# A change to a kernel

A Trainium2 kernel in Tile for eight cores. Each change is traced through the code before it is run; then its result is given, and at the end why.

## The inputs

From the reference program:

~~~python
kernel_name = 'mk_adaln_d1_jaxref_r8_d33931'
~~~

The reference program's inputs, by name, type and shape, before any split over the cores:

~~~text
L0_attn_x: bfloat16 [2, 1024, 256]
L0_attn_weight_qkv: bfloat16 [3072, 256]
L0_attn_weight_proj: bfloat16 [256, 2048]
L0_ffn_SU_ug: bfloat16 [256]
L0_ffn_SU_dp: bfloat16 [1024]
L0_ffn_Wscale_ug: bfloat16 [2048]
L0_ffn_Wscale_dp: bfloat16 [256]
L0_ffn_W_up: bfloat16 [1024, 256]
L0_ffn_W_gate: bfloat16 [1024, 256]
L0_ffn_W_down: bfloat16 [256, 1024]
L0_c: bfloat16 [2, 256]
L0_wmod: bfloat16 [256, 1536]
~~~

## The kernel

This version passes the check below.

~~~python
import contextlib
import numpy as np
import ml_dtypes
import concourse.bass as bass
from concourse import mybir
BF = mybir.dt.bfloat16
F32 = mybir.dt.float32
ALU = mybir.AluOpType
ACTF = mybir.ActivationFunctionType
G8 = [list(range(8))]
SCALE = 1.0 / float(np.sqrt(128.0))
def input_shard_spec():
    all8 = ("core_a", "core_b", "hbm")
    grp = ("core_b", "hbm")
    return {
        "L0_attn_x": ("core_a", None, None),
        "L0_c": ("core_a", None),
        "L0_attn_weight_qkv": (grp, None),
        "L0_attn_weight_proj": (None, grp),
        "L0_ffn_W_up": (all8, None),
        "L0_ffn_W_gate": (all8, None),
        "L0_ffn_W_down": (all8, None),
    }
def _hadamard(n):
    h = np.ones((1, 1), np.float32)
    while h.shape[0] < n:
        h = np.block([[h, h], [h, -h]])
    return h
def _consts():
    had = _hadamard(128)
    k = np.arange(128)
    mask = np.where(k[None, :] >= k[:, None], 3.0e38, 0.0).astype(np.float32)
    sel = np.zeros((128, 4, 128), np.float32)
    for r in range(8):
        for p in range(16):
            for blk in range(4):
                sel[r * 16 + p, blk, (r // 4) * 64 + blk * 16 + p] = 1.0
    return np.concatenate([mask, had, -had, sel.reshape(128, 512)], axis=1).astype(ml_dtypes.bfloat16)
def kernel(tc, ins, outs):
    nc = tc.nc
    out = outs[0]
    iddram = nc.inline_tensor(np.eye(128, dtype=np.float32).astype(ml_dtypes.bfloat16), name="kident")
    cdram = nc.inline_tensor(_consts(), name="kconsts")
    with contextlib.ExitStack() as es:
        cp = es.enter_context(tc.tile_pool(name="const", bufs=1))
        wk = es.enter_context(tc.tile_pool(name="work", bufs=2))
        wo = es.enter_context(tc.tile_pool(name="wo", bufs=3))
        pp = es.enter_context(tc.tile_pool(name="pp", bufs=6))
        psS = es.enter_context(tc.psum_pool(name="psS", bufs=2))
        psO = es.enter_context(tc.psum_pool(name="psO", bufs=4))
        psM = es.enter_context(tc.psum_pool(name="psM", bufs=2))
        es.enter_context(tc.manual_schedule())
        def mps(name="m", dt=F32, w=512):
            return psM.tile([128, w], dt, name=name, tag="m")
        def sps(name="s", dt=F32, w=512):
            return psS.tile([128, w], dt, name=name, tag="s")
        def ops(name="o", dt=F32, w=258):
            return psO.tile([128, w], dt, name=name, tag="o")
        xt = cp.tile([128, 8, 256], BF, name="xt")
        xr = ins["L0_attn_x"][0].rearrange("(t p) f -> p t f", p=128)
        cc2 = cp.tile([128, 2], BF, name="cc2")
        ident = cp.tile([128, 128], BF, name="ident")
        wm = cp.tile([128, 2, 1536], BF, name="wm")
        wmr = ins["L0_wmod"].rearrange("(t p) f -> p t f", p=128)
        wq = cp.tile([128, 6, 256], BF, name="wq")
        kc = cp.tile([128, 896], BF, name="kc")
        mask = kc[:, 0:128]
        had = kc[:, 128:256]
        nhad = kc[:, 256:384]
        sel = kc[:, 384:896].rearrange("p (b t) -> p b t", b=4)
        rows = cp.tile([14, 128], BF, name="rows")
        wug = cp.tile([128, 2, 256], BF, name="wug")
        wdn = cp.tile([32, 1024], BF, name="wdn")
        wp = cp.tile([128, 2, 512], BF, name="wp")
        nc.sync.dma_start(out=xt[:, 0:2, :], in_=xr[:, 0:2, :])
        nc.sync.dma_start(out=cc2[:], in_=ins["L0_c"][0].rearrange("(t p) -> p t", p=128))
        nc.sync.dma_start(out=xt[:, 2:4, :], in_=xr[:, 2:4, :])
        nc.sync.dma_start(out=ident[:], in_=iddram[:, :])
        nc.sync.dma_start(out=wq[:], in_=ins["L0_attn_weight_qkv"].rearrange("(t p) f -> p t f", p=128))
        nc.sync.dma_start(out=wm[:, :, 0:512], in_=wmr[:, :, 0:512])
        nc.sync.dma_start(out=xt[:, 4:8, :], in_=xr[:, 4:8, :])
        nc.sync.dma_start(out=kc[:], in_=cdram[:, :])
        nc.sync.dma_start(out=wm[:, :, 512:1536], in_=wmr[:, :, 512:1536])
        nc.sync.dma_start(out=rows[0:8, :], in_=ins["L0_ffn_SU_dp"].rearrange("(t f) -> t f", f=128))
        nc.sync.dma_start(out=rows[8:10, :], in_=ins["L0_ffn_SU_ug"].rearrange("(t f) -> t f", f=128))
        nc.sync.dma_start(out=rows[10:12, :], in_=ins["L0_ffn_Wscale_dp"].rearrange("(t f) -> t f", f=128))
        pid = nc.sync.partition_id()
        ws = ins["L0_ffn_Wscale_ug"].rearrange("(u t f) -> u t f", u=2, f=128)
        nc.sync.dma_start(out=rows[12:14, :], in_=ws[:, bass.ds(pid, 1), :].rearrange("u t f -> (u t) f"))
        nc.sync.dma_start(out=wp[:], in_=ins["L0_attn_weight_proj"].rearrange("(t p) f -> p t f", p=128))
        nc.sync.dma_start(out=wug[:, 0, :], in_=ins["L0_ffn_W_up"][:, :])
        nc.sync.dma_start(out=wug[:, 1, :], in_=ins["L0_ffn_W_gate"][:, :])
        nc.sync.dma_start(out=wdn[:], in_=ins["L0_ffn_W_down"][:, :])
        wrm = cp.tile([128, 512], BF, name="wrm")
        nc.vector.memset(wrm[:], 0.0)
        tl = cp.tile([128, 1], F32, name="tl")
        nc.scalar.activation(tl[:], wrm[:, 0:1], ACTF.Tanh)
        vS = cp.tile([128, 8, 130], BF, name="vS")
        nc.vector.memset(vS[:, :, 128:130], 1.0)
        wps = mps("warm")
        def warm(n, w=512):
            for _ in range(n):
                nc.tensor.matmul(wps[:, 0:w], lhsT=wrm[:, 0:128], rhs=wrm[:, 0:w], start=True, stop=True)
        warm(9)
        stats = cp.tile([128, 8, 6], F32, name="stats")
        mv = cp.tile([128, 8, 2], F32, name="mv")
        rstd = cp.tile([128, 8], F32, name="rstd")
        ve = cp.tile([128, 8], F32, name="ve")
        nhalf = cp.tile([128, 8], F32, name="nhalf")
        nc.gpsimd.memset(nhalf[:], -0.5)
        nmr = cp.tile([128, 8], F32, name="nmr")
        xn = cp.tile([128, 8, 256], BF, name="xn")
        hT = cp.tile([128, 2, 1024], BF, name="hT")
        qT = cp.tile([128, 8, 4, 128], BF, name="qT")
        kT = cp.tile([128, 1024], BF, name="kT")
        wqT = cp.tile([128, 2, 768], BF, name="wqT")
        modT = cp.tile([128, 12], F32, name="modT")
        g1a = cp.tile([128, 2], F32, name="g1a")
        def ln_stats(j, n=2):
            for t in range(2 * j, 2 * j + n):
                nc.vector.bn_stats(stats[:, t, :], xt[:, t, :])
            for t in range(2 * j, 2 * j + n):
                nc.vector.bn_aggr(mv[:, t, :], stats[:, t, :])
            s = slice(2 * j, 2 * j + n)
            nc.vector.tensor_scalar(ve[:, s], mv[:, s, 1], 1e-5, None, ALU.add)
            nc.gpsimd.tensor_tensor(rstd[:, s], ve[:, s], nhalf[:, s], ALU.pow)
        def norm_dve(t):
            nc.vector.tensor_scalar(xn[:, t, :], xt[:, t, :], mv[:, t, 0:1], rstd[:, t:t + 1], ALU.subtract, ALU.mult)
        def norm_act(t):
            nc.vector.scalar_tensor_tensor(nmr[:, t:t + 1], mv[:, t, 0:1], -1.0, rstd[:, t:t + 1], ALU.mult, ALU.mult)
            nc.scalar.activation(xn[:, t, :], xt[:, t, :], ACTF.Identity, scale=rstd[:, t:t + 1], bias=nmr[:, t:t + 1])
        def ln_transpose(j):
            p0 = ops("xT", BF, 256)
            p1 = ops("xT", BF, 256)
            for u in range(2):
                for f, ps in ((0, p0), (1, p1)):
                    nc.tensor.transpose(ps[:, u * 128:u * 128 + 128], xn[:, 2 * j + u, f * 128:f * 128 + 128], ident[:])
            nc.scalar.activation(hT[:, 0, j * 256:j * 256 + 256], p0[:], ACTF.Identity, scale=g1a[:, 0:1], bias=modT[:, 0:1])
            nc.vector.tensor_scalar(hT[:, 1, j * 256:j * 256 + 256], p1[:], g1a[:, 1:2], modT[:, 1:2], ALU.mult, ALU.add)
        def k_half(hf):
            tok = slice(hf * 512, hf * 512 + 512)
            ps = ops("k", F32, 512)
            for t in range(2):
                nc.tensor.matmul(ps[:], lhsT=wqT[:, t, 512:640], rhs=hT[:, t, tok], start=(t == 0), stop=(t == 1))
            nc.scalar.copy(kT[:, tok], ps[:])
        def q_half(hf, h):
            tok = slice(hf * 512, hf * 512 + 512)
            ps = ops("q", F32, 512)
            for t in range(2):
                nc.tensor.matmul(ps[:], lhsT=wqT[:, t, h * 128:h * 128 + 128], rhs=hT[:, t, tok], start=(t == 0), stop=(t == 1))
            dst = qT[:, 4 * hf:4 * hf + 4, h, :]
            src = ps[:].rearrange("p (b q) -> p b q", b=4)
            if hf == 0 or h != 3:
                nc.scalar.copy(dst, src)
            else:
                nc.vector.tensor_copy(dst, src)
        def v_half(hf):
            ps = ops("v", F32, 512)
            for m in range(4):
                for t in range(2):
                    nc.tensor.matmul(ps[:, m * 128:m * 128 + 128], lhsT=hT[:, t, hf * 512 + m * 128:hf * 512 + m * 128 + 128], rhs=wqT[:, t, 640:768], start=(t == 0), stop=(t == 1))
            nc.vector.tensor_copy(vS[:, 4 * hf:4 * hf + 4, 0:128], ps[:].rearrange("p (m d) -> p m d", m=4))
        ln_stats(0)
        ch = cp.tile([128, 2], F32, name="ch")
        nc.vector.tensor_scalar(ch[:], cc2[:], 0.5, None, ALU.mult)
        th = cp.tile([128, 2], F32, name="th")
        nc.scalar.activation(th[:], cc2[:], ACTF.Tanh, scale=0.5)
        scT = cp.tile([128, 2], BF, name="scT")
        nc.vector.scalar_tensor_tensor(scT[:], th[:], 1.0, ch[:], ALU.add, ALU.mult)
        ps = mps("mod1")
        ln_stats(1)
        pws = []
        for t in range(2):
            pw = sps("wt", BF, 768)
            for m in range(6):
                nc.tensor.transpose(pw[:, m * 128:m * 128 + 128], wq[:, m, t * 128:t * 128 + 128], ident[:])
            pws.append(pw)
        norm_act(1)
        norm_dve(0)
        nc.scalar.copy(wqT[:, 0, :], pws[0][:])
        nc.vector.tensor_copy(wqT[:, 1, :], pws[1][:])
        for o in range(4):
            for t in range(2):
                nc.tensor.matmul(ps[:, o:o + 1], lhsT=wm[:, t, o * 128:o * 128 + 128], rhs=scT[:, t:t + 1], start=(t == 0), stop=(t == 1))
        nc.vector.tensor_scalar(g1a[:], ps[:, 2:4], 1.0, None, ALU.add)
        nc.vector.tensor_copy(modT[:, 0:4], ps[:, 0:4])
        norm_dve(2)
        norm_dve(3)
        ln_transpose(0)
        warm(1)
        ln_transpose(1)
        warm(1)
        ln_stats(2)
        ln_stats(3)
        for t in range(4, 8):
            norm_dve(t)
        k_half(0)
        q_half(0, 0)
        q_half(0, 1)
        q_half(0, 2)
        q_half(0, 3)
        v_half(0)
        vec = cp.tile([128, 14], F32, name="vec")
        def t_vec():
            ps = mps("vt", BF, 16)
            nc.tensor.transpose(ps[:, 0:14], rows[:], ident[0:14, 0:14])
            nc.vector.tensor_copy(vec[:], ps[:, 0:14])
        def clamp_gate(dst, src, tmp):
            nc.gpsimd.tensor_scalar(tmp, src, 0.0, 2.0, ALU.is_ge, ALU.mult)
            nc.gpsimd.tensor_scalar(tmp, tmp, -1.0, None, ALU.add)
            nc.gpsimd.tensor_tensor(dst, src, tmp, ALU.mult)
            nc.gpsimd.tensor_scalar(dst, dst, 0.25, None, ALU.max)
            nc.gpsimd.tensor_tensor(dst, dst, tmp, ALU.mult)
        def diag(dst, col):
            nc.gpsimd.tensor_tensor(dst, ident[:], col.broadcast_to([128, 128]), ALU.mult)
        gate = cp.tile([128, 12], F32, name="gate")
        gtmp = cp.tile([128, 12], F32, name="gtmp")
        dga = cp.tile([128, 2, 128], BF, name="dga")
        pay = cp.tile([128, 784], BF, name="pay")
        nc.vector.memset(pay[:, 780:784], 0.0)
        def t_mod():
            ps = mps("mod2")
            for o in range(4, 12):
                for t in range(2):
                    nc.tensor.matmul(ps[:, o:o + 1], lhsT=wm[:, t, o * 128:o * 128 + 128], rhs=scT[:, t:t + 1], start=(t == 0), stop=(t == 1))
            nc.vector.tensor_copy(modT[:, 4:12], ps[:, 4:12])
            clamp_gate(gate[:, 4:12], modT[:, 4:12], gtmp[:, 4:12])
            for t in range(2):
                diag(dga[:, t, :], gate[:, 4 + t:5 + t])
        def t_payx():
            gw = wk.tile([128, 6], F32, name="gw")
            nc.gpsimd.tensor_scalar(gw[:, 0:2], modT[:, 8:10], 1.0, None, ALU.add)
            nc.gpsimd.tensor_copy(gw[:, 2:4], modT[:, 6:8])
            nc.gpsimd.tensor_tensor(gw[:, 4:6], gate[:, 10:12], vec[:, 10:12], ALU.mult)
            nc.gpsimd.tensor_copy(pay[:, 768:774], gw[:])
            nc.gpsimd.tensor_tensor(pay[:, 774:780], gw[:], pay[:, 768:774], ALU.subtract)
        wpT = cp.tile([128, 4, 256], BF, name="wpT")
        def t_wp(pr):
            ps = mps("wpt")
            for h in range(2):
                for t in range(2):
                    nc.tensor.matmul(ps[:, h * 256 + t * 128:h * 256 + t * 128 + 128], lhsT=wp[:, t, (2 * pr + h) * 128:(2 * pr + h) * 128 + 128], rhs=dga[:, t, :], start=True, stop=True)
            nc.scalar.copy(wpT[:, 2 * pr:2 * pr + 2, :], ps[:].rearrange("p (h f) -> p h f", h=2))
        dg = cp.tile([128, 2, 128], BF, name="dg")
        wt1 = cp.tile([128, 2, 256], BF, name="wt1")
        wd1 = cp.tile([128, 256], BF, name="wd1")
        bt = [cp.tile([128, 8, 32], F32, name="bt%d" % s) for s in range(4)]
        wall = cp.tile([128, 8, 784], BF, name="wall")
        def t_dg():
            for u in range(2):
                diag(dg[:, u, :], vec[:, 12 + u:13 + u])
        def t_wt1():
            ps = mps("wt1p")
            for t in range(2):
                for u in range(2):
                    nc.tensor.matmul(ps[:, t * 256 + u * 128:t * 256 + u * 128 + 128], lhsT=wug[:, u, t * 128:t * 128 + 128], rhs=dg[:, u, :], start=True, stop=True)
            nc.scalar.copy(wt1[:], ps[:].rearrange("p (t f) -> p t f", t=2))
        def t_wdt():
            ps = mps("wdt", BF, 256)
            for b in range(8):
                nc.tensor.transpose(ps[:, b * 32:b * 32 + 32], wdn[:, b * 128:b * 128 + 128], ident[0:32, 0:32])
            nc.vector.tensor_copy(wd1[:], ps[:])
        def t_wh():
            ps = mps("wh")
            for a in range(2):
                for t in range(2):
                    nc.tensor.matmul(ps[:, a * 256:a * 256 + 256], lhsT=(nhad if a == 1 and t == 1 else had), rhs=wt1[:, t, :], start=(t == 0), stop=(t == 1))
            for a in range(2):
                nc.vector.tensor_scalar(pay[:, a * 256:a * 256 + 256], ps[:, a * 256:a * 256 + 256], vec[:, 8 + a:9 + a], 1.0 / 16.0, ALU.mult, ALU.mult)
        def t_wdh():
            ps = mps("wdh", F32, 256)
            nc.tensor.matmul(ps[:], lhsT=had, rhs=wd1[:], start=True, stop=True)
            nc.vector.tensor_scalar(bt[0][:].rearrange("p b o -> p (b o)"), ps[:], 1.0 / 32.0, None, ALU.mult)
            for s in range(3):
                src = bt[s][:].rearrange("p (a c d) o -> p c a (d o)", c=2, d=1 << s)
                dst = bt[s + 1][:].rearrange("p (a c d) o -> p c a (d o)", c=2, d=1 << s)
                nc.gpsimd.tensor_tensor(dst[:, 0], src[:, 0], src[:, 1], ALU.add)
                nc.gpsimd.tensor_tensor(dst[:, 1], src[:, 0], src[:, 1], ALU.subtract)
            nc.gpsimd.tensor_tensor(pay[:, 512:768].rearrange("p (b o) -> p b o", b=8), bt[3][:], vec[:, 0:8].unsqueeze(2).broadcast_to([128, 8, 32]), ALU.mult)
        def exch(dst, src, **pat):
            with tc.collective(replica_groups=G8, shared_outs=[dst], sems=1) as cc:
                (recv,) = cc.sems
                inc = cc.remote_dma_broadcast_einops(dst, src, remote_sem=recv, **pat)
                cc.wait_inc(recv, inc, acquire=[dst])
        def t_wgather():
            exch(wall[:], pay[:], repeat="R p f -> S p R f")
        GB = cp.tile([128, 256], F32, name="GB")
        gcol = cp.tile([128, 2, 4, 64], BF, name="gcol")
        mx = cp.tile([128, 2, 4], F32, name="mx")
        def t_gcol():
            nc.vector.tensor_tensor(mx[:], wall[:, 0:8:4, 768:772], wall[:, 0:8:4, 774:778], ALU.add)
            for b in range(2):
                for hl in range(2):
                    nc.gpsimd.tensor_copy(gcol[:, b, 2 * hl:2 * hl + 2], wall[:, 4 * b, 772 + 6 * hl:774 + 6 * hl].unsqueeze(2).broadcast_to([128, 2, 64]))
        def t_GB():
            ps = mps("gb", F32, 256)
            for b in range(2):
                for t in range(2):
                    for hl in range(2):
                        nc.tensor.matmul(ps[64 * b:64 * b + 64, t * 128:t * 128 + 128], lhsT=gcol[:, b, 2 * hl + t, :], rhs=ident[:], start=(hl == 0), stop=(hl == 1))
            nc.scalar.copy(GB[:], ps[:])
        rl = cp.tile([128, 8, 4], F32, name="rl")
        part = [cp.tile([128, 4, 256], BF, name="part%d" % c) for c in range(2)]
        rec = [cp.tile([128, 1024], BF, name="rec%d" % c) for c in range(2)]
        order = [3, 0, 1, 4, 2, 5, 6, 7]
        units = []
        for i in order:
            ks = list(range(i))
            ks.insert((i + 1) // 2, i)
            for n, k in enumerate(ks):
                units.append((i, k, n == 0, n == len(ks) - 1))
        P = {}
        O = {}
        def emit_qk(u):
            i, k, first, last = units[u]
            s = sps()
            nc.tensor.matmul(s[:], lhsT=kT[:, k * 128:k * 128 + 128], rhs=qT[:, i].rearrange("p h q -> p (h q)"), start=True, stop=True)
            p = pp.tile([128, 4, 128], BF, name="p", tag="p")
            nc.scalar.activation(p[:].rearrange("p h q -> p (h q)"), s[:], ACTF.Exp, scale=SCALE)
            if k == i:
                nc.vector.tensor_tensor(p[:], p[:], mask.unsqueeze(1).broadcast_to([128, 4, 128]), ALU.min)
            P[u] = p
        def emit_pv(u):
            i, k, first, last = units[u]
            if first:
                O[i] = [ops(), ops()]
            p = P.pop(u)
            for h in range(4):
                o = O[i][h // 2]
                nc.tensor.matmul(o[:, (h % 2) * 129:(h % 2) * 129 + 129], lhsT=p[:, h, :], rhs=vS[:, k, 0:129], start=(first and h % 2 == 0), stop=(last and h % 2 == 1), skip_group_check=True)
            if last:
                on = wo.tile([128, 4, 128], BF, name="on", tag="on")
                for j in range(2):
                    ov = O[i][j][:].rearrange("p (h d) -> p h d", h=2)
                    nc.vector.reciprocal(rl[:, i, 2 * j:2 * j + 2], ov[:, :, 128])
                    nc.vector.tensor_tensor(on[:, 2 * j:2 * j + 2, :], ov[:, :, 0:128], rl[:, i, 2 * j:2 * j + 2].unsqueeze(2).broadcast_to([128, 2, 128]), ALU.mult)
                return on
        def emit_tr(i, on):
            pt = mps("oT", BF)
            for h in range(4):
                nc.tensor.transpose(pt[:, h * 128:h * 128 + 128], on[:, h, :], ident[:])
            ot = wk.tile([128, 4, 128], BF, name="ot", tag="ot")
            nc.vector.tensor_copy(ot[:].rearrange("p h q -> p (h q)"), pt[:])
            return ot
        def emit_proj(i, ot):
            pj = mps("pj", F32, 256)
            for h in range(4):
                nc.tensor.matmul(pj[:], lhsT=ot[:, h, :], rhs=wpT[:, h, :], start=(h == 0), stop=(h == 3))
            nc.vector.scalar_tensor_tensor(part[i // 4][:, i % 4, :], xt[:, i, :], 0.25, pj[:], ALU.mult, ALU.add)
        def finish_last(i, on):
            ots = []
            for j in range(2):
                pt = mps("oT", BF, 256)
                for h in range(2):
                    nc.tensor.transpose(pt[:, h * 128:h * 128 + 128], on[:, 2 * j + h, :], ident[:])
                ot = wk.tile([128, 2, 128], BF, name="otl", tag="otl")
                (nc.scalar.copy if j == 0 else nc.vector.tensor_copy)(ot[:].rearrange("p h q -> p (h q)"), pt[:])
                ots.append(ot)
            pj = ops("pj", F32, 256)
            for h in range(4):
                nc.tensor.matmul(pj[:], lhsT=ots[h // 2][:, h % 2, :], rhs=wpT[:, h, :], start=(h == 0), stop=(h == 3))
            nc.vector.scalar_tensor_tensor(part[i // 4][:, i % 4, :], xt[:, i, :], 0.25, pj[:], ALU.mult, ALU.add)
        class Ffn:
            def __init__(self, c):
                self.c = c
            def sel(self):
                px = mps("x1", F32, 256)
                rv = rec[self.c][:].rearrange("p (b f) -> p b f", b=4)
                for b in range(4):
                    nc.tensor.matmul(px[:], lhsT=sel[:, b, :], rhs=rv[:, b, :], start=(b == 0), stop=(b == 3))
                st = wk.tile([128, 6], F32, name="st", tag="st")
                m2 = wk.tile([128, 4], F32, name="m2", tag="m2")
                nc.vector.bn_stats(st[:], px[:])
                nc.vector.bn_aggr(m2[:, 0:2], st[:])
                nc.vector.tensor_scalar(m2[:, 3:4], m2[:, 1:2], 1e-5, None, ALU.add)
                nc.gpsimd.tensor_tensor(m2[:, 2:3], m2[:, 3:4], nhalf[:, 0:1], ALU.pow)
                self.px = px
                self.xn2 = wk.tile([128, 256], BF, name="xn2", tag="xn2")
                nc.vector.tensor_scalar(self.xn2[:], px[:], m2[:, 0:1], m2[:, 2:3], ALU.subtract, ALU.mult)
            def tr(self):
                pts = [mps("x2T", BF, 128), ops("x2T", BF, 128)]
                for t in range(2):
                    nc.tensor.transpose(pts[t][:], self.xn2[:, t * 128:t * 128 + 128], ident[:])
                self.h2 = wk.tile([128, 2, 128], BF, name="h2", tag="h2")
                for t in range(2):
                    for b in range(2):
                        wx = mx[:, b, :]
                        src = pts[t][:, b * 64:b * 64 + 64]
                        dst = self.h2[:, t, b * 64:b * 64 + 64]
                        if t == 0:
                            nc.scalar.activation(dst, src, ACTF.Identity, scale=wx[:, t:t + 1], bias=wx[:, 2 + t:3 + t])
                        else:
                            nc.vector.tensor_scalar(dst, src, wx[:, t:t + 1], wx[:, 2 + t:3 + t], ALU.mult, ALU.add)
                self.x1 = wk.tile([128, 256], F32, name="x1", tag="x1")
                nc.scalar.copy(self.x1[:], self.px[:])
                self.gT = wk.tile([128, 8, 128], BF, name="gT", tag="gT")
            def _ug(self, dst, n, off):
                for r in range(2):
                    for t in range(2):
                        nc.tensor.matmul(dst[:, r * 128:r * 128 + 128], lhsT=wall[:, 2 * n + r, t * 256 + off:t * 256 + off + 128], rhs=self.h2[:, t, :], start=(t == 0), stop=(t == 1))
            def gate(self, n):
                pg = sps("pg", F32, 256)
                self._ug(pg, n, 128)
                self.sg = wo.tile([128, 256], F32, name="sg", tag="sg")
                nc.scalar.activation(self.sg[:], pg[:], ACTF.Silu)
            def up(self, n):
                pu = ops("pu", F32, 256)
                self._ug(pu, n, 0)
                nc.vector.tensor_tensor(self.gT[:, 2 * n:2 * n + 2, :].rearrange("p r q -> p (r q)"), self.sg[:], pu[:], ALU.mult)
            def down(self, n):
                if n == 0:
                    self.py = ops("py", F32, 256)
                py = self.py
                for k in (2 * n, 2 * n + 1):
                    nc.tensor.matmul(py[:].rearrange("p (r o) -> p r o", r=8), lhsT=self.gT[:, k, :], rhs=wall[:, :, 512 + k * 32:544 + k * 32], start=(k == 0), stop=(k == 7))
            def fin(self):
                    py = self.py
                    y1 = wk.tile([128, 256], F32, name="y1", tag="y1")
                    nc.vector.tensor_tensor(y1[:], py[:], GB[:], ALU.mult)
                    self.yo = wk.tile([128, 256], BF, name="yo", tag="yo")
                    nc.vector.tensor_tensor(self.yo[:], y1[:], self.x1[:], ALU.add)
            def gather(self):
                c = self.c
                ev = cp.tile([128, 8, 256], BF, name="ev%d" % c)
                exch(ev[:], self.yo[:], repeat="R p f -> S p R f")
                for b in range(2):
                    dst = out[b, c * 512:c * 512 + 512, :].rearrange("(q r) f -> q r f", r=8)
                    nc.sync.dma_start(out=dst, in_=ev[b * 64:b * 64 + 64])
        fa, fb = Ffn(0), Ffn(1)
        nu = len(units)
        todo = {u: [] for u in range(nu + 12)}
        def at(u, f):
            todo[u].append(f)
        at(0, lambda: ln_transpose(2))
        at(0, lambda: ln_transpose(3))
        at(1, lambda: k_half(1))
        at(1, lambda: q_half(1, 0))
        at(1, t_vec)
        at(1, t_mod)
        at(1, t_dg)
        at(2, lambda: q_half(1, 1))
        at(2, lambda: q_half(1, 2))
        at(3, lambda: q_half(1, 3))
        at(3, lambda: v_half(1))
        at(4, t_wdt)
        at(5, lambda: t_wp(0))
        at(6, lambda: t_wp(1))
        at(7, t_wdh)
        at(9, t_wt1)
        at(10, t_payx)
        at(11, t_wh)
        at(13, t_wgather)
        at(27, t_gcol)
        at(27, fa.sel)
        at(30, t_GB)
        at(31, fa.tr)
        emit_qk(0)
        emit_qk(1)
        for u in range(nu):
            if u + 2 < nu:
                emit_qk(u + 2)
            on = emit_pv(u)
            if on is not None:
                i = units[u][0]
                cell = {}
                def f_tr(i=i, on=on, cell=cell):
                    cell["ot"] = emit_tr(i, on)
                def f_pj(i=i, cell=cell):
                    emit_proj(i, cell["ot"])
                if u < nu - 1:
                    at(u + 3, f_tr)
                    at(u + 6, f_pj)
                    if i == 2:
                        at(u + 6, lambda: exch(rec[0][:], part[0][:].rearrange("p b f -> p (b f)"), rearrange="R (p S) f -> S (R p) f"))
                else:
                    last = (lambda: finish_last(i, on),)
            for f in todo[u]:
                f()
        for u in range(nu, nu + 12):
            for f in todo[u]:
                f()
        nc.scalar.activation(tl[:], wrm[:, 0:1], ACTF.Silu)
        nc.scalar.activation(tl[:], wrm[:, 0:1], ACTF.Silu)
        fa.gate(0)
        last[0]()
        fa.up(0)
        exch(rec[1][:], part[1][:].rearrange("p b f -> p (b f)"), rearrange="R (p S) f -> S (R p) f")
        fa.gate(1)
        fa.up(1)
        fa.gate(2)
        fa.up(2)
        fa.gate(3)
        fa.up(3)
        fa.down(0)
        fa.down(1)
        fb.sel()
        fa.down(2)
        fa.down(3)
        for _ in range(4):
            nc.tensor.matmul(fa.px[:], lhsT=wrm[:, 0:128], rhs=wrm[:, 0:256], start=True, stop=True)
        fb.tr()
        fa.fin()
        fa.gather()
        for n in range(4):
            fb.gate(n)
            fb.up(n)
        for n in range(4):
            fb.down(n)
        fb.fin()
        fb.gather()
~~~

## The check

Each version is built for the chip and then run in the instruction-level simulator with its race detector on. The run must end, and the outputs must be finite and agree with the reference within bounds. A version can fail by a data race, a semaphore race, a deadlock, NaN or inf, wrong values, a read of memory that it has not written, or a refusal by the build. The simulator fills memory that was never written with NaN and refuses most reads of bytes that still belong to an earlier tile. Tile gives a tile its slot at its first write; tiles of one tag take their slots in the order in which the code first writes them, while other ready work may be reordered; a deadlock over slots is found when the kernel is built.

## Change 1, to the kernel above

~~~diff
--- before.py
+++ after.py
@@ -45,11 +45,13 @@
         cp = es.enter_context(tc.tile_pool(name="const", bufs=1))
         wk = es.enter_context(tc.tile_pool(name="work", bufs=2))
         wo = es.enter_context(tc.tile_pool(name="wo", bufs=3))
+        ep = es.enter_context(tc.tile_pool(name="ep", bufs=1))
         pp = es.enter_context(tc.tile_pool(name="pp", bufs=6))
         psS = es.enter_context(tc.psum_pool(name="psS", bufs=2))
         psO = es.enter_context(tc.psum_pool(name="psO", bufs=4))
         psM = es.enter_context(tc.psum_pool(name="psM", bufs=2))
-        es.enter_context(tc.manual_schedule())
+        ms = contextlib.ExitStack()
+        ms.enter_context(tc.manual_schedule())
         def mps(name="m", dt=F32, w=512):
             return psM.tile([128, w], dt, name=name, tag="m")
         def sps(name="s", dt=F32, w=512):
@@ -360,6 +362,23 @@
             for h in range(4):
                 nc.tensor.matmul(pj[:], lhsT=ots[h // 2][:, h % 2, :], rhs=wpT[:, h, :], start=(h == 0), stop=(h == 3))
             nc.vector.scalar_tensor_tensor(part[i // 4][:, i % 4, :], xt[:, i, :], 0.25, pj[:], ALU.mult, ALU.add)
+        okc = cp.tile([128, 8, 4], F32, name="okc")
+        oks = cp.tile([128, 1], F32, name="oks")
+        okb = cp.tile([128, 1], BF, name="okb")
+        onec = cp.tile([128, 128], BF, name="onec")
+        nc.gpsimd.memset(onec[:], 1.0)
+        cell2 = {}
+        def check_sums():
+            nc.vector.tensor_scalar(okc[:], rl[:], 1e-20, None, ALU.is_ge)
+            nc.vector.scalar_tensor_tensor(okc[:], rl[:], 1e20, okc[:], ALU.is_le, ALU.mult)
+            nc.vector.reduce_sum(oks[:], okc[:].rearrange("p b h -> p (b h)"), axis=mybir.AxisListType.X)
+            nc.vector.tensor_copy(okb[:], oks[:])
+        def count_bad():
+            cell2["ps"] = mps("cnt", F32, 2)
+            nc.tensor.matmul(cell2["ps"][:, 0:1], lhsT=onec[:], rhs=okb[:], start=True, stop=True)
+        def put_flag(yo):
+            nc.vector.tensor_scalar(yo[:, 256:257], cell2["ps"][:, 0:1], 4095.5, None, ALU.is_lt)
+            nc.vector.tensor_copy(yo[:, 257:258], yo[:, 256:257])
         class Ffn:
             def __init__(self, c):
                 self.c = c
@@ -417,15 +436,17 @@
                     py = self.py
                     y1 = wk.tile([128, 256], F32, name="y1", tag="y1")
                     nc.vector.tensor_tensor(y1[:], py[:], GB[:], ALU.mult)
-                    self.yo = wk.tile([128, 256], BF, name="yo", tag="yo")
-                    nc.vector.tensor_tensor(self.yo[:], y1[:], self.x1[:], ALU.add)
-            def gather(self):
+                    self.yo = wk.tile([128, 258], BF, name="yo", tag="yo")
+                    nc.vector.tensor_tensor(self.yo[:, 0:256], y1[:], self.x1[:], ALU.add)
+            def gather(self, flag=False):
                 c = self.c
-                ev = cp.tile([128, 8, 256], BF, name="ev%d" % c)
-                exch(ev[:], self.yo[:], repeat="R p f -> S p R f")
+                w = 258 if flag else 256
+                ev = ep.tile([128, 8, w], BF, name="ev%d" % c, tag="ev%d" % c)
+                exch(ev[:], self.yo[:, 0:w], repeat="R p f -> S p R f")
                 for b in range(2):
                     dst = out[b, c * 512:c * 512 + 512, :].rearrange("(q r) f -> q r f", r=8)
-                    nc.sync.dma_start(out=dst, in_=ev[b * 64:b * 64 + 64])
+                    nc.sync.dma_start(out=dst, in_=ev[b * 64:b * 64 + 64, :, 0:256])
+                return ev
         fa, fb = Ffn(0), Ffn(1)
         nu = len(units)
         todo = {u: [] for u in range(nu + 12)}
@@ -487,12 +508,14 @@
         exch(rec[1][:], part[1][:].rearrange("p b f -> p (b f)"), rearrange="R (p S) f -> S (R p) f")
         fa.gate(1)
         fa.up(1)
+        check_sums()
         fa.gate(2)
         fa.up(2)
         fa.gate(3)
         fa.up(3)
         fa.down(0)
         fa.down(1)
+        count_bad()
         fb.sel()
         fa.down(2)
         fa.down(3)
@@ -500,7 +523,14 @@
             nc.tensor.matmul(fa.px[:], lhsT=wrm[:, 0:128], rhs=wrm[:, 0:256], start=True, stop=True)
         fb.tr()
         fa.fin()
-        fa.gather()
+        put_flag(fa.yo)
+        ev = fa.gather(flag=True)
+        flag = cp.tile([1, 8], mybir.dt.int32, name="flag")
+        fsum = cp.tile([1, 8], F32, name="fsum")
+        nc.gpsimd.tensor_copy(fsum[:], ev[0:1, :, 256])
+        for w in (4, 2, 1):
+            nc.gpsimd.tensor_tensor(fsum[:, 0:w], fsum[:, 0:w], fsum[:, w:2 * w], ALU.add)
+        nc.gpsimd.tensor_copy(flag[:], fsum[:])
         for n in range(4):
             fb.gate(n)
             fb.up(n)
@@ -508,3 +538,51 @@
             fb.down(n)
         fb.fin()
         fb.gather()
+        ms.close()
+        sl = es.enter_context(tc.tile_pool(name="slow", bufs=2))
+        rv = nc.values_load(flag[0:1, 0:1], min_val=0, max_val=8)
+        with tc.If(rv > 0, preferred_fallthrough_block=False):
+            mk = sl.tile([128, 128], F32, name="mk", tag="mk")
+            pm = mps("mk", BF, 128)
+            nc.tensor.transpose(pm[:], mask, ident[:])
+            nc.vector.tensor_scalar(mk[:], pm[:], 1.5e38, 2.0, ALU.subtract, ALU.mult)
+            for i in range(8):
+                n = i + 1
+                on = wo.tile([128, 4, 128], BF, name="on", tag="on")
+                for h in range(4):
+                    sc = sl.tile([128, 1024], F32, name="sc", tag="sc")
+                    for k0 in range(0, n, 4):
+                        w = min(4, n - k0) * 128
+                        ps = sps("ss")
+                        nc.tensor.matmul(ps[:, 0:w], lhsT=qT[:, i, h, :], rhs=kT[:, k0 * 128:k0 * 128 + w], start=True, stop=True)
+                        nc.scalar.copy(sc[:, k0 * 128:k0 * 128 + w], ps[:, 0:w])
+                    nc.vector.tensor_tensor(sc[:, i * 128:n * 128], sc[:, i * 128:n * 128], mk[:], ALU.min)
+                    rm = sl.tile([128, 2], F32, name="rm", tag="rm")
+                    nc.vector.reduce_max(rm[:, 0:1], sc[:, 0:n * 128], axis=mybir.AxisListType.X)
+                    nc.vector.tensor_scalar(rm[:, 1:2], rm[:, 0:1], -SCALE, None, ALU.mult)
+                    pe = sl.tile([128, 1024], BF, name="pe", tag="pe")
+                    nc.scalar.activation(pe[:, 0:n * 128], sc[:, 0:n * 128], ACTF.Exp, scale=SCALE, bias=rm[:, 1:2])
+                    pt = sps("pt", BF, 1024)
+                    for k in range(n):
+                        nc.tensor.transpose(pt[:, k * 128:k * 128 + 128], pe[:, k * 128:k * 128 + 128], ident[:])
+                    pq = sl.tile([128, 1024], BF, name="pq", tag="pq")
+                    nc.vector.tensor_copy(pq[:, 0:n * 128], pt[:, 0:n * 128])
+                    o = ops("os", F32, 129)
+                    for k in range(n):
+                        nc.tensor.matmul(o[:], lhsT=pq[:, k * 128:k * 128 + 128], rhs=vS[:, k, 0:129], start=(k == 0), stop=(k == n - 1))
+                    rs = sl.tile([128, 1], F32, name="rs", tag="rs")
+                    nc.vector.reciprocal(rs[:], o[:, 128:129])
+                    nc.vector.tensor_scalar(on[:, h, :], o[:, 0:128], rs[:], None, ALU.mult)
+                emit_proj(i, emit_tr(i, on))
+            for c in range(2):
+                exch(rec[c][:], part[c][:].rearrange("p b f -> p (b f)"), rearrange="R (p S) f -> S (R p) f")
+            for f in (Ffn(0), Ffn(1)):
+                f.sel()
+                f.tr()
+                for n in range(4):
+                    f.gate(n)
+                    f.up(n)
+                for n in range(4):
+                    f.down(n)
+                f.fin()
+                f.gather()
~~~

### Trace

1. Hunks in order.
 - Pool `ep` (bufs=1) is added, and `manual_schedule` moves to its own stack `ms`.
 - `okc`, `oks`, `okb`, `onec` and the helpers `check_sums`, `count_bad`, `put_flag` are added. `count_bad` takes a new PSUM tile from tag "m".
 - `yo` grows to 258 columns. `ev` moves to `ep` with per-c tags and width 258 or 256, and the output DMA reads columns 0:256.
 - `check_sums()` follows `fa.up(1)`, and `count_bad()` follows `fa.down(1)` just before `fb.sel()`.
 - `put_flag(fa.yo)` follows `fa.fin()`; then GPSIMD sums `ev[0:1, :, 256]` into `flag`.
 - After `fb.gather()`: `ms.close()`, pool `slow`, `values_load`, and an `If` that recomputes attention and the FFN.

2. Are all of `rl`'s bytes written before `check_sums` reads them? `rl` is [128, 8, 4]. `emit_pv` writes `rl[:, i, 2*j:2*j+2]` for j=0,1 at the last unit of each block. All eight blocks in `order` finish inside the `for u in range(nu)` loop, before `last[0]()`. The 32 values per partition are present.

3. Does the count come out right? Each healthy reciprocal gives 1, so `oks` is 32, exact in `okb` as bf16. `onec` is 128 by 128 ones, so each entry is 128 × 32 = 4096, exact in fp32. `4096 < 4095.5` is false, so the flag is 0. One bad value gives 4095, below the limit, and the flag is 1. The bound has the right sense.

4. Are the operands legal? `put_flag` has a single PSUM input on VectorE and writes bf16 into SBUF. `onec` and `fsum` are GPSIMD work in SBUF, which respects the Trainium skill's PSUM page: GpSimd cannot touch PSUM. The matmul writes one fp32 column into a tile of its own bank. `yo[:, 256:258]` is filled by the two DVE lines before `exch` sends `yo[:, 0:258]`. For `fb`, w=256, so the unwritten tail stays unsent.

5. The halving sum runs w=4: `fsum[:, 0:4] + fsum[:, 4:8]`, then 2, then 1. Input and output ranges are disjoint in each trip and all eight elements are covered. `ev[0:1, :, 256]` is within width 258.

6. SBUF: `slow` adds about 2 × (512 + 4096 + 8 + 2048 + 2048 + 4) bytes, about 17 KiB per partition. The largest existing tiles (`wall` 12.25 KiB, `qT` 8 KiB, `wm` 6 KiB and the rest) leave a wide margin under 208 KiB.

7. Now the PSUM slots of tag "m". `psM` is opened with `bufs=2`, and every `mps(...)` uses tag "m". Who holds slots when `count_bad` first writes `cnt`?
 - `fa.sel` at u=27 writes `px = mps("x1", F32, 256)` and stores `self.px = px`.
 - `fa.tr` reads it with `nc.scalar.copy(self.x1[:], self.px[:])`, but that is not its last access. Later comes `nc.tensor.matmul(fa.px[:], lhsT=wrm[:, 0:128], ...)`, four times, after `fb.sel()`, `fa.down(2)` and `fa.down(3)`.
 - A tile's release depends on all its accessors, so `fa.px` keeps a slot, call it A, from `fa.sel` to those four matmuls. Meanwhile `gb`, `x2T`, the `oT` and the earlier `pj` tiles pass through slot B one at a time.

8. The tail of the unchanged kernel, for comparison of counts: A holds `fa.px`; `fb.sel` writes its `px` into B; the four matmuls end A; `fb.tr` writes `x2T` into A. The live maximum is exactly two, with no spare slot.

9. With the change, does `cnt` end before `fb.sel` needs its slot? `count_bad` does `cell2["ps"] = mps("cnt", F32, 2)` and its matmul fills slot B. Its reader is `put_flag`, `nc.vector.tensor_scalar(yo[:, 256:257], cell2["ps"][:, 0:1], ...)`, called after `fb.sel()`, the four matmuls, `fb.tr()` and `fa.fin()`. So B stays occupied across `fb.sel`.

10. `fb.sel` first writes its `px` through `nc.tensor.matmul(px[:], lhsT=sel[:, b, :], ...)`. A is held by `fa.px`, whose last accessors stand later in the same TensorE stream. B is held by `cnt`, whose reader stands later in the DVE stream than `fb.sel`'s `nc.vector.bn_stats(st[:], px[:])`, which itself needs this `px`. In written order neither slot can come free: TensorE waits on itself through A, and TensorE and DVE wait on each other through B.

11. Could reordering free one? This region is still inside `tc.manual_schedule()`; `ms.close()` comes only after `fb.gather()`. If the four matmuls were nevertheless drawn ahead, `fb.px` would take A, and `fb.tr` would next want a slot for `mps("x2T", BF, 128)`. A then frees only after `nc.scalar.copy(self.x1[:], self.px[:])`, which follows on ScalarE the activation that reads that `x2T`. B frees only at `put_flag`, written after `fb.tr`. A second hoist, such as that of `fa.fin` and `put_flag` past `fb.tr`'s DVE work, would be needed, so the same shortage recurs.

12. The `If` block, briefly: `pt` of 1024 bf16 is one 2 KiB bank, `os` fits tag "o", and `mk` becomes ±3e38, finite in fp32. It frees no slot for the earlier tail.

13. Weighing: the counting logic, the operands, the flag reduction and the space hold up. The extra live tile in a two-slot PSUM tag does not: `fa.px`, `cnt` and `fb.px` must coexist, and the release of each old one is written after the need for the new one. It is met on the written order irrespective of timing. The forecast is a slot deadlock, found when the kernel is built.

Verdict before the run: it deadlocks (chance of passing: 9 in 100).

### Result

The version deadlocked.

~~~text
concourse.bass_interp.DeadlockException: Deadlock detected!
Tile x1_1025 (needed by I-1026, InstMatmult from kernel.py::389) is waiting for a slot of tag 'm' of pool 'psM' (bufs=2); all of that tag's slots are held by cnt_1023, x1_828.
If the tiles on a line above must be live at the same time, raise bufs= for their tag or give some of them another tag.
Core 0, ins I-1027, InstMatmult from kernel.py::389 deadlocked waiting for instruction I-1026, InstMatmult from kernel.py::389 to start in instruction I-1027
Core 0, ins I-1028, InstMatmult from kernel.py::389 deadlocked waiting for instruction I-1027, InstMatmult from kernel.py::389 to start in instruction I-1028
Core 0, ins I-1032, InstBNStats from kernel.py::392 deadlocked waiting for instruction I-1029, InstMatmult from kernel.py::389 to complete in instruction I-1032
Core 0, ins I-1033, InstBNStatsAggregate from kernel.py::393 deadlocked waiting for instruction I-1032, InstBNStats from kernel.py::392 to complete in instruction I-1033
Core 0, ins I-1034, InstTensorScalarPtr from kernel.py::394 deadlocked waiting for instruction I-1033, InstBNStatsAggregate from kernel.py::393 to complete in instruction I-1034
Core 0, ins I-1035, InstTensorTensor from kernel.py::395 deadlocked waiting for instruction I-1034, InstTensorScalarPtr from kernel.py::394 to complete in instruction I-1035
Core 0, ins I-1037, InstTensorScalarPtr from kernel.py::398 deadlocked waiting for instruction I-1035, InstTensorTensor from kernel.py::395 to complete in instruction I-1037
Core 0, ins I-1037, InstTensorScalarPtr from kernel.py::398 deadlocked waiting for instruction I-1033, InstBNStatsAggregate from kernel.py::393 to complete in instruction I-1037
Core 0, ins I-1037, InstTensorScalarPtr from kernels/tile_own_e0
~~~

## Trying a fix

Steps 7 to 10 found this fault. In the message, x1_828 is `fa.px` and cnt_1023 is the tile from `count_bad`; they fill the two slots that x1_1025, `fb.sel`'s `px`, needs for I-1026. The repair must end `cnt` before `fb.sel`. The message is cut.

~~~diff
--- before.py
+++ after.py
@@ -368,5 +368,5 @@
         onec = cp.tile([128, 128], BF, name="onec")
         nc.gpsimd.memset(onec[:], 1.0)
-        cell2 = {}
+        oka = cp.tile([128, 1], F32, name="oka")
         def check_sums():
             nc.vector.tensor_scalar(okc[:], rl[:], 1e-20, None, ALU.is_ge)
@@ -375,8 +375,9 @@
             nc.vector.tensor_copy(okb[:], oks[:])
         def count_bad():
-            cell2["ps"] = mps("cnt", F32, 2)
-            nc.tensor.matmul(cell2["ps"][:, 0:1], lhsT=onec[:], rhs=okb[:], start=True, stop=True)
+            ps = mps("cnt", F32, 2)
+            nc.tensor.matmul(ps[:, 0:1], lhsT=onec[:], rhs=okb[:], start=True, stop=True)
+            nc.vector.tensor_copy(oka[:], ps[:, 0:1])
         def put_flag(yo):
-            nc.vector.tensor_scalar(yo[:, 256:257], cell2["ps"][:, 0:1], 4095.5, None, ALU.is_lt)
+            nc.vector.tensor_scalar(yo[:, 256:257], oka[:], 4095.5, None, ALU.is_lt)
             nc.vector.tensor_copy(yo[:, 257:258], yo[:, 256:257])
         class Ffn:
~~~

The copy into `oka` is the last access of `cnt` and stands before `fb.sel`, so its slot goes to `fb.px`, while `fa.px` keeps the other until the four matmuls, as in the unchanged tail. 32 bytes of SBUF per partition are added, and 4096 stays exact in fp32. The main risk is a second fault so far hidden: the collectives inside the `If`, the reused `ev` tags, or the 258-column exchange have not yet been run. Chance of passing: 77 in 100.

The patched version passed the check.

The run confirms that the patched lines build and pass; it was not made on a chip. The patch cures the fault: `cnt` ends at its copy into `oka`, and count, flag and slow arm stay as the change wrote them. It costs one VectorE copy, for which the first matmul of `fb.sel` must wait, since it takes the slot that `cnt` held. The printed result does not show whether the `If` arm ran. The words "must end `cnt` before `fb.sel`" are too strict: the message also offers another tag, and tag "s" has no first write between `count_bad()` and `put_flag(fa.yo)`. That repair was not run.

## Why change 1 failed

A first write into a full tag can go ahead only if all accessors of one holder can finish without waiting for that write. The rule comes from Tile's slot accounting, which the message applies. Before the change, `fa.px` was the only tile of tag "m" still held when `fb.sel` began, so its `px` had the second slot of `psM`.

On a chip. The build stops while the instructions are being ordered, so no program exists and nothing reaches a chip.

The trace in hindsight. Steps 7 to 10 decided it and hold. Step 11 weighs a reordering that the message does not show and that was not run.

One remark in step 5 is false: "Input and output ranges are disjoint in each trip". `fsum[:, 0:w]` is both the output and the first input; only the second input, `fsum[:, w:2 * w]`, is disjoint from the output. The update is in place, element on element, and the deadlock does not turn on it.

The patched version settles that the count and the flag build and pass; the printed result gives no values from the slow arm.

To carry over. When a change adds a tile to a tag, list the tiles that hold its slots at each later first write of that tag. Where they fill its bufs, check that the accessors of one of them can all finish without waiting for that write.
